# A change to a kernel

A Trainium2 kernel in raw Bass. Each change is traced through the code before it is run; then its result is given, and at the end why.

## The inputs

From the reference program:

~~~python
kernel_name = 'mk_conv_seq_d2_conv_nhwc512_17ea09'
~~~

The reference program's inputs, by name, type and shape:

~~~text
x: float32 [8, 32, 32, 512]
L0_conv_gn_scale: float32 [512]
L0_conv_gn_bias: float32 [512]
L0_conv_w_qkv: float32 [512, 1536]
L0_conv_b_qkv: float32 [1536]
L0_conv_w_out: float32 [512, 512]
L0_conv_b_out: float32 [512]
L1_conv_ln_g: float32 [512]
L1_conv_ln_b: float32 [512]
L1_conv_wq: float32 [512, 512]
L1_conv_bq: float32 [512]
L1_conv_wv: float32 [512, 512]
L1_conv_bv: float32 [512]
L1_conv_dw_w: float32 [512, 1, 7, 7]
L1_conv_dw_b: float32 [512]
L1_conv_pw_w: float32 [2, 512, 1, 1]
L1_conv_mq_w: float32 [512, 512]
L1_conv_mq_b: float32 [512]
L1_conv_mk_w: float32 [512, 512]
L1_conv_mk_b: float32 [512]
L1_conv_mv_w: float32 [512, 512]
L1_conv_mv_b: float32 [512]
L1_conv_mo_w: float32 [512, 512]
L1_conv_mo_b: float32 [512]
L1_conv_mlp_w: float32 [512, 512]
L1_conv_mlp_b: float32 [512]
~~~

## The kernel

This version passes the check below. Parts that the changes do not touch are left out, as marked.

~~~python
from contextlib import ExitStack
import concourse.bass as bass
from concourse import mybir
F32 = mybir.dt.float32
F32R = mybir.dt.float32r
U32 = mybir.dt.uint32
ACT = mybir.ActivationFunctionType
ALU = mybir.AluOpType
AX = mybir.AxisListType.X
P = 128
B = 8
TOK = 1024
C = 512
CT = C // P
TT = TOK // P
# ... lines 16 to 28 left out
        self.nc, self.at, self.end = nc, start, end
    def take(self, name, shape, dt=F32):
        size = 4
        for n in shape[1:]:
            size *= n
        size = (size + 31) // 32 * 32
        assert self.at + size <= self.end, (name, self.at + size - self.end)
        t = self.nc.alloc_sbuf_tensor_at(name, shape, dt, offset=self.at)
        self.at += size
        return t
def raw(ap):
    return ap.bitcast(F32)
# ... lines 41 to 51 left out
def layer0(nc, x, gn_scale, gn_bias, w_qkv, b_qkv, w_out, b_out, x2, n_images=B):
# ... lines 53 to 57 left out
    with ExitStack() as ctx:
        def sem(name):
            return ctx.enter_context(nc.semaphore("a_" + name))
        ps = ctx.enter_context(nc.psum_tensor("a_ps", [P, 8, 512], F32))
# ... lines 62 to 69 left out
        vec = R.take("a_vec", [P, 20])
# ... lines 71 to 91 left out
        S = Region(nc, split, SB_END)
# ... lines 93 to 103 left out
        W = Region(nc, v_at, v_at + 32768)
        wq_raw = W.take("a_wq_raw", [P, CT, 3 * C])
        wo_raw = W.take("a_wo_raw", [P, CT, C])
        W = Region(nc, work, split)
        rows = W.take("a_rows", [20, P])
        bo_raw = W.take("a_bo_raw", [P, C])
        bv_wide = W.take("a_bv_wide", [P, CT, P])
        wq_ld, wo_ld, wql_ok = [sem(f"s_wq{k}") for k in range(CT)], sem("s_wo"), sem("s_wql")
        ld, cst, spl, pe_s, chn = sem("s_ld"), sem("s_cst"), sem("s_spl"), sem("s_pe"), sem("s_chn")
# ... lines 113 to 117 left out
        st_ok, st_ps, var_ok, rstd_ok = sem("st_ok"), sem("st_ps"), sem("var_ok"), sem("rstd_ok")
        chain = sem("chain")
        xn_ok, xh_ok, xl_ok = sem("xn_ok"), sem("xh_ok"), sem("xl_ok")
# ... lines 121 to 126 left out
        cleared = [*x_ld, *r_ld, o_st, *s_ld, xt_ps, xt_sb, bn_ok, bn_ag, st_ok, st_ps, var_ok, rstd_ok, chain,
                   xn_ok, xh_ok, xl_ok, pr_ps, qk_sb, vh_ok, vl_ok, staged, score, max_ok, exp_ok, tr_ps, ph_ok,
# ... lines 129 to 142 left out
        mv = small[:, 8:16].rearrange("p (c m) -> p c m", m=2)
# ... lines 144 to 147 left out
        def keep_tile(act, t):
            return act.activation(xt[:, :, t * P:(t + 1) * P], ps[:, t % 4, :].rearrange("p (c n) -> p c n", c=CT),
                                  ACT.Copy)
# ... lines 151 to 155 left out
        def moments(dve, link, p):
            dve.wait_ge(bn_ok, 2 * CT * (p + 1))
            for c in range(CT):
                dve.bn_aggr(mv[:, c, :], bn[:, c, :, :].rearrange("p s k -> p (s k)")).then_inc(bn_ag, 1)
            dve.wait_ge(bn_ag, CT * (p + 1))
            link(dve.tensor_tensor(small[:, 16:20], mv[:, :, 0], mv[:, :, 0], ALU.mult))
            dve.tensor_copy(small[:, 0:4], mv[:, :, 0]).then_inc(st_ok, 1)
            dve.tensor_tensor(small[:, 4:8], small[:, 16:20], mv[:, :, 1], ALU.add).then_inc(st_ok, 1)
        def variance(dve, link, p):
# ... lines 165 to 167 left out
            link(dve.tensor_tensor(small[:, 28:32], small[:, 24:28], small[:, 28:32], ALU.subtract))
            dve.tensor_scalar(small[:, 28:32], small[:, 28:32], 0.0, 1e-6, ALU.max, ALU.add).then_inc(var_ok, 1)
        def affine(dve, link, p):
            dve.wait_ge(rstd_ok, p + 1)
            link(dve.tensor_tensor(small[:, 32:36], small[:, 32:36], vec[:, 0:4], ALU.mult))
            link(dve.tensor_tensor(small[:, 36:40], small[:, 20:24], small[:, 32:36], ALU.mult))
            link(dve.tensor_tensor(small[:, 36:40], vec[:, 4:8], small[:, 36:40], ALU.subtract))
# ... lines 175 to 177 left out
        def high(act, c):
            return act.activation(xh[:, c, :], xt[:, c, :], ACT.Copy)
        def low(dve, c):
            return dve.tensor_tensor(xl[:, c, :], xt[:, c, :], raw(xh[:, c, :]), ALU.subtract)
        def project(pe, g, chunks=range(CT)):
            kind, m, s = groups[g]
            for k in chunks:
# ... lines 185 to 190 left out
                for e, (a, b) in enumerate(pairs):
# ... lines 192 to 195 left out
        def early(pe, p):
            for k in range(CT):
                pe.wait_ge(xh_ok, CT * p + k + 1)
                pe.wait_ge(xl_ok, CT * p + k + 1)
# ... lines 200 to 204 left out
        with nc.Block() as block:
# ... lines 206 to 217 left out
            def _(pool):
# ... lines 219 to 230 left out
                pool.tensor_tensor(small[:, 32:36], small[:, 28:32], neg_half[:], ALU.pow).then_inc(rstd_ok, 1)
            @block.scalar
            def _(act):
# ... lines 234 to 236 left out
                for k in range(CT):
                    act.wait_ge(wq_ld[k], 16)
                    act.activation(wqh[:, k, :], wq_raw[:, k, :], ACT.Copy).then_inc(spl, 1)
                    act.wait_ge(xn_ok, k + 1)
                    high(act, k).then_inc(xh_ok, 1)
                act.wait_ge(wo_ld, 32)
                act.activation(woh[:], wo_raw[:], ACT.Copy).then_inc(spl, 1)
            @block.tensor
            def _(pe):
# ... lines 246 to 252 left out
                pe.transpose(ps[:, 4, 0:20], rows[:], ident[0:20, 0:20]).then_inc(pe_s, 1)
# ... lines 254 to 260 left out
                mm.then_inc(pe_s, 1)
# ... lines 262 to 264 left out
            def _(dve):
# ... lines 266 to 273 left out
                dve.wait_ge(pe_s, 1)
                dve.tensor_copy(vec[:], ps[:, 4, 0:20]).then_inc(chn, 1)
                dve.wait_ge(chn, 1)
                dve.tensor_scalar(bq[:], vec[:, 8:12], QSCALE, None, ALU.mult).then_inc(chn, 1)
                dve.tensor_copy(bv_wide[:], vec[:, 16:20].unsqueeze(2).to_broadcast([P, CT, P])).then_inc(chn, 1)
# ... lines 279 to 282 left out
                for k in range(CT):
                    dve.wait_ge(spl, k + 1)
                    dve.tensor_tensor(wql[:, k, :], wq_raw[:, k, :], raw(wqh[:, k, :]), ALU.subtract)\
                       .then_inc(wql_ok, 1)
                    dve.wait_ge(xh_ok, k + 1)
                    low(dve, k).then_inc(xl_ok, 1)
                dve.wait_ge(spl, CT + 1)
                dve.tensor_tensor(wol[:], wo_raw[:], raw(woh[:]), ALU.subtract).then_inc(chn, 1)
                dve.wait_ge(pe_s, 2)
# ... lines 292 to 294 left out
        EACH.update({s.num: CT for s in (bn_ag, xn_ok, xh_ok, xl_ok)})
        EACH.update({st_ok.num: 2, st_ps.num: 1, var_ok.num: 1, rstd_ok.num: 1})
# ... lines 297 to 305 left out
        def sync_image(sp, r):
            at = counted(r)
            more = r + 1 < n_images
            def copies(h):
# ... lines 310 to 313 left out
                for half in range(2):
                    rows_ = slice(HD * half, HD * half + HD)
                    sp.dma_start(raw(qs[rows_, j, :]), qk[own_half(h), p, :]).then_inc(s_ld[j], 16)
                    sp.dma_start(raw(kl[rows_, j, :]), qk[own_half(h), CT + p, :]).then_inc(s_ld[j], 16)
# ... lines 318 to 353 left out
        def tensor_image(pe, r):
# ... lines 355 to 401 left out
            def output(b, part):
# ... lines 403 to 409 left out
                for kt in range(4 * part, 4 * part + 4):
                    for e, q_ in enumerate((ph, pl)):
# ... lines 412 to 415 left out
            def out_tile(t):
# ... lines 417 to 425 left out
                for k in range(CT):
# ... lines 427 to 432 left out
                    for e, (a, b) in enumerate(((ah[k][:, n], woh[:, k, :]), (ah[k][:, n], wol[:, k, :]),
# ... lines 434 to 461 left out
        def scalar_image(act, r):
            at = counted(r)
            more = r + 1 < n_images
            def evict(g):
# ... lines 466 to 471 left out
                if kind == "v":
                    act.activation(v[:, :, m, 0:HD], by_head(ps[:, g % 8, :]), ACT.Copy).then_inc(vh_ok, 1)
# ... lines 474 to 476 left out
                else:
                    act.activation(qk[:, m, s * HALF:(s + 1) * HALF], ps[:, g % 8, :], ACT.Identity,
                                   bias=vec[:, 8 + m:9 + m]).then_inc(qk_sb, 1)
            for g in range(len(groups) - LATE):
                evict(g)
            for i_ in range(U + 7):
                if 6 <= i_ <= U + 4 and i_ % 2 == 0:
# ... lines 484 to 488 left out
                    act.activation(fold_t[own_half(h), :], ps[other_half(h), 6 + b % 2, 0:256], ACT.Copy)\
                        .then_inc(fold_cp, 1)
                if 2 <= i_ < U + 2:
                    u = i_ - 2
                    b = u // 2
                    for g in range(2):
# ... lines 495 to 498 left out
                        act.activation(ph[:, b % 2, 4 * g:4 * g + 4, (u % 2) * P:(u % 2 + 1) * P],
                                       ps[:, 4 + n % 2, :].rearrange("p (k q) -> p k q", k=4),
                                       ACT.Copy).then_inc(ph_ok, 1)
# ... lines 502 to 510 left out
                if i_ in SPLIT_AT:
                    c, n = SPLIT_AT[i_]
                    act.wait_ge(att_ok, at(att_ok, 2 * NB * (c + 1) if c < CT - 1 else U // 2 - NB + (i_ - U) // 2 + 1))
                    act.activation(ah[c][:, n], qk[:, c, n], ACT.Copy).then_inc(ah_ok, 1)
            if more:
# ... lines 516 to 518 left out
                for c in range(CT):
                    act.wait_ge(xn_ok, at(xn_ok, CT + c + 1))
                    high(act, c).then_inc(xh_ok, 1)
        def vector_image(dve, r):
# ... lines 523 to 528 left out
            for g, (kind, m, s) in enumerate(groups):
                if kind == "v":
                    dve.wait_ge(vh_ok, at(vh_ok, m + 1))
                    dve.tensor_tensor(v[:, :, m, HD:P], by_head(ps[:, g % 8, :]), raw(v[:, :, m, 0:HD]),
                                      ALU.subtract).then_inc(vl_ok, 1)
            for i_ in range(U + 7):
# ... lines 535 to 546 left out
                if 2 <= i_ < U + 2:
                    u = i_ - 2
                    b = u // 2
                    for g in range(2):
# ... lines 551 to 553 left out
                        dve.tensor_tensor(pl[here], ps[:, 4 + n % 2, :].rearrange("p (k q) -> p k q", k=4),
                                          raw(ph[here]), ALU.subtract).then_inc(pl_ok, 1)
# ... lines 556 to 558 left out
                if i_ in SPLIT_AT:
                    c, n = SPLIT_AT[i_]
                    dve.wait_ge(ah_ok, at(ah_ok, list(SPLIT_AT).index(i_) + 1))
                    dve.tensor_tensor(al[c][:, n], qk[:, c, n], raw(ah[c][:, n]), ALU.subtract)\
# ... lines 563 to 567 left out
            def split(c):
                dve.wait_ge(xh_ok, at(xh_ok, CT + c + 1))
                low(dve, c).then_inc(xl_ok, 1)
# ... lines 571 to 597 left out
        def gpsimd_image(pool, r):
            at = counted(r)
            more = r + 1 < n_images
            def stage(h, parts):
                j, n = h % 2, STAGE * h
                hi = kh[:, j, :]
                if 0 in parts:
                    pool.wait_ge(s_ld[j], at(s_ld[j], 64 * (h // 2 + 1)))
                    pool.tensor_scalar(hi, raw(qs[:, j, :]), 1.0, 0.0, ALU.mult, ALU.add).then_inc(staged, 1)
                    pool.wait_ge(staged, at(staged, n + 1))
                    pool.tensor_tensor(qs[HD:P, j, :], raw(qs[HD:P, j, :]), raw(hi[HD:P, :]), ALU.subtract)\
                        .then_inc(staged, 1)
                    pool.wait_ge(staged, at(staged, n + 2))
                if 1 in parts:
                    pool.tensor_scalar(qs[0:HD, j, :], raw(hi[0:HD, :]), 1.0, 0.0, ALU.mult, ALU.add)\
                        .then_inc(staged, 1)
                    pool.wait_ge(staged, at(staged, n + 3))
                    pool.tensor_scalar(hi, raw(kl[:, j, :]), 1.0, 0.0, ALU.mult, ALU.add).then_inc(staged, 1)
                    pool.wait_ge(staged, at(staged, n + 4))
                if 2 in parts:
                    pool.tensor_tensor(kl[:, j, :], raw(kl[:, j, :]), raw(hi), ALU.subtract).then_inc(staged, 1)
# ... lines 619 to 634 left out
            for t in range(TT):
                pool.wait_ge(r_ld[t], at(r_ld[t], 16))
                pool.tensor_tensor(tok[t], tok[t], bout[:], ALU.add).then_inc(res_ok, 1)
                if more and t == POWER_AT:
                    pool.wait_ge(res_ok, at(res_ok, t + 1))
                    pool.wait_ge(var_ok, at(var_ok, 2))
                    pool.tensor_tensor(small[:, 32:36], small[:, 28:32], neg_half[:], ALU.pow)\
                        .then_inc(rstd_ok, 1)
                    pool.wait_ge(rstd_ok, at(rstd_ok, 2))
# ... lines 644 to 664 left out
        first_nums = [s.num for s in (*wq_ld, wo_ld, wql_ok, ld, cst, spl, pe_s, chn)]
        assert max(first_nums) + 1 == min(nums) and len(first_nums) == min(nums) - min(first_nums)
        nc.all_engine_barrier(sems_to_clear=range(min(first_nums), max(nums) + 1))
def layer1(nc, x2, ln_g, ln_b, wq, bq, wv, bv, dw_w, dw_b, pw_w, mq_w, mq_b, mk_w, mk_b, mv_w, mv_b,
# ... lines 669 to 692 left out
    act_taps = [(d, j) for d, (x, y) in enumerate(PAIRS) for j in range(1, POOL_TAPS[y])]
    pe_taps = [(c, n) for c in range(CT) for n in range(first_pe[c], KS * KS)]
    pe_upto = [sum(e[0] <= c for e in pe_taps) for c in range(CT)]
    with ExitStack() as ctx:
        def sem(name):
            return ctx.enter_context(nc.semaphore("b_" + name))
        ps = ctx.enter_context(nc.psum_tensor("b_ps", [P, 8, 512], F32))
        R = Region(nc, SB_START, SB_END)
        names = ("wq", "wqm", "wvk", "wvv", "mo", "mlp")
        wh = {n: R.take(f"b_{n}_hi", [P, CT, C], F32R) for n in names}
        wl = {n: R.take(f"b_{n}_lo", [P, CT, C], F32R) for n in names}
        ident = R.take("b_ident", [P, P])
        lng = R.take("b_lng", [P, C])
        lnb = R.take("b_lnb", [P, C])
        bqw = R.take("b_bqw", [P, C])
        bmo = R.take("b_bmo", [P, C])
        bmlp = R.take("b_bmlp", [P, C])
        refs = R.take("b_refs", [P, 2, NS])
        ref = R.take("b_ref", [P, 2, KT])
        pos = R.take("b_pos", [P, 2, KT])
        low_at = R.take("b_low_at", [P, 2, KT])
        row_at = R.take("b_row_at", [P, KT])
        idx = R.take("b_idx", [P, 2, KT], U32)
        near = R.take("b_near", [P, 2, 2, KT])
        share = R.take("b_share", [P, 2, 2, KT])
        vec = R.take("b_vec", [P, 40])
        dww = R.take("b_dww", [P, CT, KS * KS])
        bqm = R.take("b_bqm", [P, CT])
        bkm = R.take("b_bkm", [P, CT])
        bvm = R.take("b_bvm", [P, CT])
        neg_half = R.take("b_neg_half", [P, CT])
        bn = R.take("b_bn", [P, TT, 6])
        mv = R.take("b_mv", [P, TT, 2])
        rstd = R.take("b_rstd", [P, TT])
        nbn = R.take("b_nbn", [P, TT, 6])
        zmv = R.take("b_zmv", [P, TT, 2])
        zrs = R.take("b_zrs", [P, TT])
        znm = R.take("b_znm", [P, TT])
        znb = R.take("b_znb", [P, TT])
        neg_max = R.take("b_neg_max", [P, U * QG])
        row_sum = R.take("b_row_sum", [P, U * QG])
        row_inv = R.take("b_row_inv", [P, U * QG])
        x_at = R.at
        xs = R.take("b_xs", [P, TT, C])
        q_at = R.at
        qh = R.take("b_qh", [P, CT, TOK], F32R)
        ql = R.take("b_ql", [P, CT, TOK], F32R)
        l_at = R.at
        xh, xl, ln = [], [], []
        for s in range(2):
            if s == 0:
                xh.append(R.take(f"b_xh{s}", [P, CT, C], F32R))
            ln.append(Region(nc, R.at, SB_END).take(f"b_ln{s}", [P, CT, C]))
            xl.append(R.take(f"b_xl{s}", [P, CT, C], F32R))
            if s == 1:
                xh.append(R.take(f"b_xh{s}", [P, CT, C], F32R))
        t_at = R.at
        assert t_at + 16384 <= SB_END
        E = Region(nc, q_at, l_at)
        qpad = E.take("b_qpad", [P, CT, PADW * PADW])
        prod = E.take("b_prod", [P, PRODUCTS, NS])
        own = E.take("b_own", [P, 2, NS])
        E = Region(nc, t_at, SB_END)
        acc = E.take("b_acc", [P, CT, NS])
        o = E.take("b_o", [P, CT, NS])
        diag = E.take("b_diag", [P, DIAGS, P])
        E = Region(nc, t_at, SB_END)
        ith = E.take("b_it_hi", [P, KT, 2, NK], F32R)
        itl = E.take("b_it_lo", [P, KT, 2, NK], F32R)
        it = E.take("b_it", [P, KT, C])
        gt = Region(nc, x_at, q_at).take("b_gt", [P, KT, 2, 2 * C])
        E = Region(nc, x_at, q_at)
        kch = E.take("b_kc_hi", [P, CT, NK], F32R)
        kcl = E.take("b_kc_lo", [P, CT, NK], F32R)
        vh = E.take("b_v_hi", [P, KT, C], F32R)
        vl = E.take("b_v_lo", [P, KT, C], F32R)
        E = Region(nc, l_at, t_at)
        qs = E.take("b_qs", [P, SLOTS, TOK], F32R)
        kh = E.take("b_kh", [P, SLOTS, NK], F32R)
        kl = E.take("b_kl", [P, SLOTS, NK], F32R)
        prob = E.take("b_prob", [P, 2, QG, NK])
        E = Region(nc, t_at, SB_END)
        ph = E.take("b_ph", [P, 2, KT, 512], F32R)
        pl = E.take("b_pl", [P, 2, KT, 512], F32R)
        z = Region(nc, l_at + 16384, t_at).take("b_z", [P, TT, C])
        E = Region(nc, t_at, SB_END)
        zn = E.take("b_zn", [P, 2, C])
        zh = E.take("b_zh", [P, 2, CT, P], F32R)
# ... lines 781 to 787 stand in the diff
        wide = W.take("b_wide", [P, 2, CT, P])
        bo_raw = W.take("b_bo_raw", [P, C])
        bm_raw = W.take("b_bm_raw", [P, C])
        assert W.at <= SB_END
        x_ld = [sem(f"x_ld{t}") for t in range(TT)]
        z_ld = [sem(f"z_ld{t}") for t in range(TT)]
        s_ld = [sem(f"s_ld{j}") for j in range(SLOTS)]
        o_st = [sem(f"o_st{j}") for j in range(2)]
        g_ld = [sem(f"g_ld{j}") for j in range(2 * KT)]
        (bn_ok, bn_ag, var_ok, rstd_ok, ln1, ln_ok, xh_ok, xl_ok, pad_ok, q_ps, q_sb, dg_ok, dg_used, tap, ptap, prod_ok,
         gelu_ok, qh_ps, qh_sb, ql_sb, off_ps, tanh_ok, pos_ok, idx_ok, near_ok, share_ok, it_ok, ih_ok, il_ok, k_ps, k_sb,
         kl_sb, v_ps, vh_ok, vl_ok, score, max_ok, exp_ok, inv_ok, sc_ok, tr_ps, ph_ok, pl_ok, av_ps, ah_ok, al_ok,
         mo_ps, z1_ok, z_ok, zvar, zrstd, zn_ok, nb_ok, zt_ps, zh_ok, zl_ok, ml_ps, y_ok, ge_ok, out_ok, chain) = singles = [
            sem(n) for n in (
                "bn_ok bn_ag var_ok rstd_ok ln1 ln_ok xh_ok xl_ok pad_ok q_ps q_sb dg_ok dg_used tap ptap prod_ok "
                "gelu_ok qh_ps qh_sb ql_sb off_ps tanh_ok pos_ok idx_ok near_ok share_ok it_ok ih_ok il_ok k_ps k_sb "
                "kl_sb v_ps vh_ok vl_ok score max_ok exp_ok inv_ok sc_ok tr_ps ph_ok pl_ok av_ps ah_ok al_ok "
                "mo_ps z1_ok z_ok zvar zrstd zn_ok nb_ok zt_ps zh_ok zl_ok ml_ps y_ok ge_ok out_ok chain").split()]
        nums = [s.num for s in [*x_ld, *z_ld, *s_ld, *o_st, *g_ld, *singles]]
        assert sorted(nums) == list(range(min(nums), max(nums) + 1))
        ld, cst, hi_ok, lo_ok, pe_s, chn = (sem("s_" + n) for n in ("ld", "cst", "hi", "lo", "pe", "chn"))
        wt_sb, mlp_hi = sem("s_wt"), sem("s_mlp_hi")
        mo_hi, w_ld = sem("s_mo_hi"), {n: sem("s_" + n) for n in raws}
        N_LD = 15
        def centre(dve, t):
            return dve.scalar_tensor_tensor(ln[t // 4][:, t % 4, :], xs[:, t, :], mv[:, t, 0:1], lng[:],
                                            ALU.subtract, ALU.mult)
        def scale(dve, t):
            here = ln[t // 4][:, t % 4, :]
            return dve.scalar_tensor_tensor(here, here, rstd[:, t:t + 1], lnb[:], ALU.mult, ALU.add)
        def high(act, t):
            return act.activation(xh[t // 4][:, t % 4, :], ln[t // 4][:, t % 4, :], ACT.Copy)
        def low(dve, t):
            return dve.tensor_tensor(xl[t // 4][:, t % 4, :], ln[t // 4][:, t % 4, :], raw(xh[t // 4][:, t % 4, :]),
                                     ALU.subtract)
        def three(pe, bank, left, right, first, last):
            (lh, ll), (rh, rl) = left, right
            for e, (a, b) in enumerate(((lh, rh), (lh, rl), (ll, rh))):
                mm = pe.matmul(bank, a, b, start=first and e == 0, stop=last and e == 2)
            return mm
        Q_BANK = (0, 1, 6, 7, 4, 5, 2, 3)
        def project(pe, s, c, k):
            n = slice(c * P, (c + 1) * P)
            return three(pe, ps[:, Q_BANK[4 * s + c], :], (xh[s][:, k, n], xl[s][:, k, n]),
                         (wh["wq"][:, k, :], wl["wq"][:, k, :]), k == 0, k == CT - 1)
        def prepared(dve, t, n):
            centre(dve, t).then_inc(ln1, 1)
            dve.wait_ge(ln1, n)
            scale(dve, t).then_inc(ln_ok, 1)
        with nc.Block() as block:
            @block.sync
            def _(sp):
                for n, w in (("wq", wq), ("wv", wv)):
                    sp.dma_start(raws[n][:], w.rearrange("(t p) n -> p t n", p=P)).then_inc(w_ld[n], 16)
                for n, vv in enumerate((bq, bv, mq_b, mk_b, mv_b)):
                    sp.dma_start(rows[4 * n:4 * n + 4, :], vv.rearrange("(t p) -> t p", p=P)).then_inc(ld, 16)
                sp.dma_start(rows[20:28, :], pw_w.rearrange("k (t p) -> (k t) p", p=P)).then_inc(ld, 16)
                sp.dma_start(rows[28:32, :], dw_b.rearrange("(t p) -> t p", p=P)).then_inc(ld, 16)
                sp.dma_start(rows[32:36, :], ln_g.rearrange("(t p) -> t p", p=P)).then_inc(ld, 16)
                sp.dma_start(rows[36:40, :], ln_b.rearrange("(t p) -> t p", p=P)).then_inc(ld, 16)
                sp.dma_start(dww[:], dw_w.rearrange("(t p) k -> p t k", p=P)).then_inc(ld, 16)
                for d, s in ((lng, ln_g), (lnb, ln_b), (bqw, bq), (bo_raw, mo_b), (bm_raw, mlp_b)):
                    sp.dma_start(d[:], s.partition_broadcast(P)).then_inc(ld, 16)
                for n, w in (("mq", mq_w), ("mk", mk_w), ("mv", mv_w)):
                    sp.dma_start(raws[n][:], w.rearrange("(t p) n -> p t n", p=P)).then_inc(w_ld[n], 16)
                for t in range(TT):
                    sp.dma_start(xs[:, t, :], x2[0, t * P:(t + 1) * P, :]).then_inc(x_ld[t], 16)
                for n, w in (("mo", mo_w), ("mlp", mlp_w)):
                    sp.dma_start(raws[n][:], w.rearrange("(t p) n -> p t n", p=P)).then_inc(w_ld[n], 16)
                sp.wait_ge(ld, N_LD * 16)
            @block.gpsimd
            def _(pool):
                make_identity(pool, ident, cst)
                pool.memset(neg_half[:], -0.5).then_inc(cst, 1)
                pool.wait_ge(cst, 3)
                pool.iota(refs[:, 0, :], [[1, GRID], [0, GRID]], base=0, channel_multiplier=0,
                          allow_small_or_imprecise_dtypes=True).then_inc(cst, 1)
                pool.wait_ge(cst, 4)
                pool.iota(refs[:, 1, :], [[0, GRID], [1, GRID]], base=0, channel_multiplier=0,
                          allow_small_or_imprecise_dtypes=True).then_inc(cst, 1)
                pool.wait_ge(cst, 5)
                for s in range(2):
                    here = slice(4 * s, 4 * s + 4)
# ... lines 871 to 876 stand in the diff
                act.wait_ge(w_ld["wq"], 16)
                act.activation(wh["wq"][:], raws["wq"][:], ACT.Copy).then_inc(hi_ok, 1)
                for t in range(4):
                    act.wait_ge(ln_ok, t + 1)
                    high(act, t).then_inc(xh_ok, 1)
# ... lines 882 to 888 stand in the diff
                        act.wait_ge(w_ld["mlp"], 16)
                        act.wait_ge(chn, 1)
# ... lines 891 to 899 stand in the diff
                for w, n in enumerate(("wq", "wv")):
                    pe.wait_ge(w_ld[n], 16)
                    for k in range(CT):
                        for j in range(CT):
                            mm = pe.transpose(ps[:, 4 * w + k, j * P:(j + 1) * P],
                                              raws[n][:, j, k * P:(k + 1) * P], ident[:])
                        mm.then_inc(pe_s, 1)
                pe.wait_ge(wt_sb, 8)
                pe.wait_ge(ld, N_LD * 16)
                pe.transpose(ps[:, 0, 0:40], rows[:], ident[0:40, 0:40]).then_inc(pe_s, 1)
                for g in range(12):
                    n, wt, m = products[g // 4]
# ... lines 912 to 924 stand in the diff
                for c in range(CT):
                    for k in range(CT):
# ... lines 927 to 938 stand in the diff
                        mm = pe.transpose(ps[:, 4, (KT * c + st) * P:(KT * c + st + 1) * P],
                                          refs[:, c, st * P:(st + 1) * P], ident[:])
                mm.then_inc(pe_s, 1)
                pe.wait_ge(chn, 8)
                pe.wait_ge(w_ld["mo"], 16)
                pe.wait_ge(w_ld["mlp"], 16)
                for g, m in enumerate(("mo", "mlp")):
                    for k in range(CT):
                        mm = pe.matmul(ps[:, 2 + g, :], wide[:, g, k, :], raws[m][:, k, :], start=k == 0,
                                       stop=k == CT - 1)
                mm.then_inc(pe_s, 1)
            @block.vector
            def _(dve):
                for g in range(8):
                    dve.wait_ge(pe_s, g + 1)
                    dve.tensor_copy((wqt if g < 4 else wvt)[:, g % 4, :], ps[:, g, :]).then_inc(wt_sb, 1)
                dve.wait_ge(pe_s, 9)
                dve.tensor_copy(vec[:], ps[:, 0, 0:40]).then_inc(chn, 1)
                dve.wait_ge(hi_ok, 1)
                dve.tensor_tensor(wl["wq"][:], raws["wq"][:], raw(wh["wq"][:]), ALU.subtract).then_inc(wt_sb, 1)
                for s in range(2):
                    for t in range(4 * s, 4 * s + 4):
                        dve.wait_ge(x_ld[t], 16)
                        dve.bn_stats(bn[:, t, :], xs[:, t, :]).then_inc(bn_ok, 1)
                    for t in range(4 * s, 4 * s + 4):
                        dve.wait_ge(bn_ok, t + 1)
                        dve.bn_aggr(mv[:, t, :], bn[:, t, :]).then_inc(bn_ag, 1)
                    dve.wait_ge(bn_ag, 4 * s + 4)
                    dve.tensor_scalar(rstd[:, 4 * s:4 * s + 4], mv[:, 4 * s:4 * s + 4, 1], 1e-5, None, ALU.add)\
                       .then_inc(var_ok, 1)
                dve.wait_ge(wt_sb, 9)
                for t in range(4):
                    centre(dve, t).then_inc(ln1, 1)
                dve.wait_ge(rstd_ok, 1)
                for t in range(4):
                    dve.wait_ge(ln1, t + 1)
                    scale(dve, t).then_inc(ln_ok, 1)
                for t in range(4):
                    dve.wait_ge(xh_ok, t + 1)
                    low(dve, t).then_inc(xl_ok, 1)
# ... lines 979 to 986 stand in the diff
                        for k in range(CT):
                            dve.wait_ge(mlp_hi, k + 1)
                            dve.scalar_tensor_tensor(wl["mlp"][:, k, :], raws["mlp"][:, k, :], vec[:, 32 + k:33 + k],
                                                     raw(wh["mlp"][:, k, :]), ALU.mult, ALU.subtract).then_inc(wt_sb, 1)
                dve.wait_ge(cst, 5)
# ... lines 992 to 1015 stand in the diff
        OFF_BANK = 1
        K_BANK = (6, 7, 2, 3)
        V_BANK = (6, 7)
        MO_BANK = (0, 1, 6)
        STATS_AT = {1: (0,), 2: (1, 2), 3: (3,), 4: (4, 5), 5: (6, 7)}
        POWER_AT = (3, 5)
        LN_AT = {4: (0,), 5: (1,), 6: (2,), 7: (3, 4), 8: (5,), 9: (6,), 10: (7,)}
        LOW_AT = {5: (0,), 6: (1,), 7: (2,), 8: (3,), 9: (4,), 10: (5,), 11: (6, 7)}
        EACH = {s.num: 8 for s in (bn_ok, bn_ag, ln1, ln_ok, xh_ok, xl_ok, q_ps, q_sb, qh_ps, qh_sb, ql_sb, mo_ps,
                                   z1_ok, z_ok, zvar, zrstd, zn_ok, nb_ok, zt_ps, zh_ok, zl_ok, ml_ps, y_ok, ge_ok, out_ok)}
        EACH[zvar.num] = 2 * TT
        EACH.update({s.num: 4 for s in (pad_ok, gelu_ok, k_ps, k_sb, kl_sb)})
        EACH.update({s.num: 2 for s in (var_ok, rstd_ok, idx_ok, share_ok, ih_ok, il_ok, v_ps, vh_ok, vl_ok)})
        EACH.update({s.num: U for s in (score, max_ok, inv_ok, av_ps, ah_ok, al_ok)})
        EACH.update({s.num: KT * U for s in (tr_ps, ph_ok, pl_ok)})
        EACH.update({s.num: QG * U for s in (exp_ok, sc_ok)})
        EACH.update({s.num: 16 for s in (*x_ld, *z_ld, *g_ld)})
        EACH.update({s.num: 192 for s in s_ld})
        EACH.update({s.num: 64 for s in o_st})
        EACH.update({dg_ok.num: len(pe_taps), dg_used.num: len(pe_taps), tap.num: len(taps), ptap.num: sum(pool_ops), prod_ok.num: len(act_taps), off_ps.num: 1,
                     tanh_ok.num: 1, pos_ok.num: 7, near_ok.num: 4, it_ok.num: 4 * KT})
        steps = [0]
        def window(c, n):
            dy, dx = n // KS, n % KS
            return qpad[:, c, :].rearrange("p (y x) -> p y x", x=PADW)[
                :, dy:dy + 2 * GRID - 1:2, dx:dx + 2 * GRID - 1:2]
        def grid(ap):
            return ap.rearrange("p (y x) -> p y x", x=GRID)
        def pool_count(d, j, n):
            return sum(pool_ops[:d]) + (min(n, 2) if j == 0 else 3 * j - 1 + n)
        def counted(r):
            return lambda sem, n: r * EACH[sem.num] + n
        def sync_image(sp, r):
            at = counted(r)
            more = r + 1 < n_images
            def q_copies(h):
                j = h % SLOTS
                sp.dma_start(raw(qs[0:HD, j, :]), raw(qh[own_half(h), h // 2, :])).then_inc(s_ld[j], 16)
                sp.dma_start(raw(qs[HD:P, j, :]), raw(ql[own_half(h), h // 2, :])).then_inc(s_ld[j], 16)
            def k_copies(h):
                j = h % SLOTS
                for half in range(2):
                    rows_ = slice(HD * half, HD * half + HD)
                    sp.dma_start(raw(kh[rows_, j, :]), raw(kch[own_half(h), h // 2, :])).then_inc(s_ld[j], 16)
                    sp.dma_start(raw(kl[rows_, j, :]), raw(kcl[own_half(h), h // 2, :])).then_inc(s_ld[j], 16)
            sp.wait_ge(qh_ps, at(qh_ps, CT))
            for h in range(SLOTS):
                sp.wait_ge(qh_sb, at(qh_sb, CT + h // 2 + 1))
                sp.wait_ge(ql_sb, at(ql_sb, CT + h // 2 + 1))
                q_copies(h)
            sp.wait_ge(qh_ps, at(qh_ps, 2 * CT))
            for h in range(SLOTS):
                sp.wait_ge(k_sb, at(k_sb, h // 2 + 1))
                sp.wait_ge(kl_sb, at(kl_sb, h // 2 + 1))
                k_copies(h)
            sp.wait_ge(qh_sb, at(qh_sb, 2 * CT))
            sp.wait_ge(ql_sb, at(ql_sb, 2 * CT))
            sp.wait_ge(k_sb, at(k_sb, CT))
            sp.wait_ge(kl_sb, at(kl_sb, CT))
            for h in range(SLOTS, NH):
                sp.wait_ge(score, at(score, GR * (h - SLOTS + 1)))
                q_copies(h)
                k_copies(h)
            sp.wait_ge(score, at(score, U))
            for t in range(TT):
                if t == TT // 2:
                    sp.wait_ge(tr_ps, at(tr_ps, KT * U))
                sp.dma_start(z[:, t, :], x2[r, t * P:(t + 1) * P, :]).then_inc(z_ld[t], 16)
            if more:
                sp.wait_ge(av_ps, at(av_ps, U))
                for t in range(TT):
                    sp.dma_start(xs[:, t, :], x2[r + 1, t * P:(t + 1) * P, :]).then_inc(x_ld[t], 16)
            for t in range(TT):
                sp.wait_ge(out_ok, at(out_ok, t + 1))
                sp.dma_start(out[r, t * P:(t + 1) * P, :], ot[:, t % 2, :]).then_inc(o_st[t % 2], 16)
            if not more:
                for t in range(2):
                    sp.wait_ge(o_st[t], at(o_st[t], 16 * (TT // 2)))
        def tensor_image(pe, r):
            at = counted(r)
            more = r + 1 < n_images
            def projection(s, c):
                for k in range(CT):
                    if c == 0:
                        pe.wait_ge(xh_ok, at(xh_ok, 8 * (1 - s) + 4 * s + k + 1))
                        pe.wait_ge(xl_ok, at(xl_ok, 8 * (1 - s) + 4 * s + k + 1))
# ... lines 1102 to 1107 left out
            def queries(groups):
                for g in groups:
# ... lines 1110 to 1118 left out
                    for k in range(CT):
                        mm = three(pe, ps[:, QH_BANK[g], :], (wh["wqm"][:, k, n], wl["wqm"][:, k, n]),
                                   (xh[s][:, k, :], xl[s][:, k, :]), k == 0, k == CT - 1)
                    mm.then_inc(qh_ps, 1)
            for e, (c, n) in enumerate(pe_taps):
# ... lines 1124 to 1132 left out
            for st in range(KT):
                for k in range(CT):
                    if st == 0:
                        pe.wait_ge(gelu_ok, at(gelu_ok, k + 1))
                    mm = pe.matmul(ps[:, OFF_BANK, 2 * st:2 * st + 2], o[:, k, st * P:(st + 1) * P],
                                   vec[:, 20:28].rearrange("p (c k) -> p c k", c=2)[:, :, k],
# ... lines 1139 to 1141 left out
            for st in range(KT):
                pe.wait_ge(ih_ok, at(ih_ok, st + 1))
                pe.wait_ge(il_ok, at(il_ok, st + 1))
                for m in range(CT):
# ... lines 1146 to 1149 left out
                    for e in range(2):
                        f = 2 * e + st
                        mm = three(pe, ps[:, K_BANK[m], 0:NK], (wh["wvk"][:, f, n], wl["wvk"][:, f, n]),
# ... lines 1153 to 1155 left out
            def values(v, part):
# ... lines 1157 to 1160 left out
                for f in (2 * part, 2 * part + 1):
                    e, st = f // 2, f % 2
                    mm = three(pe, ps[:, V_BANK[v], :], (ith[:, st, e, n], itl[:, st, e, n]),
                               (wh["wvv"][:, f, :], wl["wvv"][:, f, :]), f == 0, f == 3)
# ... lines 1165 to 1211 left out
            def mixed(t, chunks):
# ... lines 1213 to 1215 left out
                for k in chunks:
# ... lines 1217 to 1220 left out
                    mm = three(pe, ps[:, MO_BANK[t % 3], :], (qh[:, k, n], ql[:, k, n]),
                               (wh["mo"][:, k, :], wl["mo"][:, k, :]), k == 0, k == CT - 1)
# ... lines 1223 to 1243 left out
            for t in range(TT + 3):
# ... lines 1245 to 1255 left out
                if t >= 3:
# ... lines 1257 to 1260 left out
                    for k in range(CT):
                        mm = three(pe, ps[:, 4 + u % 2, :], (zh[:, u % 2, k, :], zl[:, u % 2, k, :]),
                                   (wh["mlp"][:, k, :], wl["mlp"][:, k, :]), k == 0, k == CT - 1)
# ... lines 1264 to 1269 left out
        def scalar_image(act, r):
            at = counted(r)
            more = r + 1 < n_images
            def diagonal(e):
                c, n = pe_taps[e]
                act.activation(diag[:, e % DIAGS, :], ident[:], ACT.Copy, scale=dww[:, c, n:n + 1])\
# ... lines 1276 to 1283 left out
            def product(a):
# ... lines 1285 to 1289 left out
                act.activation(grid(prod[:, a % PRODUCTS, :]), window(y, j), ACT.Copy, scale=dww[:, y, j:j + 1])\
# ... lines 1291 to 1299 left out
            for c in range(CT):
                act.wait_ge(tap, at(tap, taps_upto[c]))
                act.activation(o[:, c, :], acc[:, c, :], ACT.Gelu, bias=vec[:, 28 + c:29 + c]).then_inc(gelu_ok, 1)
# ... lines 1303 to 1318 left out
            def parted(st):
                act.wait_ge(it_ok, at(it_ok, 4 * st + 4))
                act.activation(ith[:, st, :, :], it[:, st, :].rearrange("p (r e) -> p e r", e=2), ACT.Copy)\
# ... lines 1322 to 1332 left out
            def values(r):
                act.wait_ge(v_ps, at(v_ps, r + 1))
                act.activation(vh[:, r, :], ps[:, V_BANK[r], :], ACT.Copy).then_inc(vh_ok, 1)
            def output(u):
                h, g = u // GR, u % GR
                act.wait_ge(av_ps, at(av_ps, u + 1))
                act.activation(qh[own_half(h), h // 2, g * 512:(g + 1) * 512],
                               ps[own_half(h), 6 + u % 2, :], ACT.Copy).then_inc(ah_ok, 1)
            def transposes(u):
                for kt in range(KT):
# ... lines 1343 to 1346 left out
                    act.activation(ph[:, u % 2, kt, :], ps[:, 4 + kt, :], ACT.Copy).then_inc(ph_ok, 1)
# ... lines 1348 to 1366 left out
            def next_high(w):
                act.wait_ge(ln_ok, at(ln_ok, 8 + w + 1))
                if w >= 4:
                    act.wait_ge(out_ok, at(out_ok, w + 1))
                high(act, w).then_inc(xh_ok, 1)
            for t in range(TT + 3):
                if 2 <= t < TT + 2:
# ... lines 1374 to 1377 left out
                    act.activation(zh[:, u % 2, :, :], ps[:, 2 + u % 2, :].rearrange("p (k q) -> p k q", k=CT),
                                   ACT.Copy).then_inc(zh_ok, 1)
                if t < TT:
                    act.wait_ge(zrstd, at(zrstd, t + 1))
                    act.activation(znb[:, t:t + 1], znm[:, t:t + 1], ACT.Copy, scale=zrs[:, t:t + 1])\
# ... lines 1383 to 1393 left out
        def vector_image(dve, r):
# ... lines 1395 to 1435 left out
            def query(g):
# ... lines 1437 to 1439 left out
                dve.scalar_tensor_tensor(ql[here].rearrange("p (c s) -> p s c", s=2)[:, s, :],
                                         ps[:, QH_BANK[g], :], bqm[:, m:m + 1],
                                         raw(qh[here]).rearrange("p (c s) -> p s c", s=2)[:, s, :],
                                         ALU.add, ALU.subtract).then_inc(ql_sb, 1)
# ... lines 1444 to 1451 left out
            dve.tensor_scalar(low_at[:], pos[:], 0.5, 0.0, ALU.subtract, ALU.max).then_inc(pos_ok, 1)
# ... lines 1453 to 1455 left out
            dve.tensor_scalar(low_at[:], low_at[:], WHOLE, None, ALU.subtract).then_inc(pos_ok, 1)
# ... lines 1457 to 1463 left out
            dve.tensor_tensor(near[:, 0], pos[:], low_at[:], ALU.subtract).then_inc(near_ok, 1)
            dve.wait_ge(near_ok, at(near_ok, 1))
            dve.tensor_scalar(near[:, 1], near[:, 0], 1.0, None, ALU.subtract).then_inc(near_ok, 1)
# ... lines 1467 to 1484 left out
            def parted(st):
                dve.wait_ge(ih_ok, at(ih_ok, st + 1))
                dve.tensor_tensor(itl[:, st, :, :], it[:, st, :].rearrange("p (r e) -> p e r", e=2),
                                  raw(ith[:, st, :, :]), ALU.subtract).then_inc(il_ok, 1)
# ... lines 1489 to 1499 left out
            for m in range(CT):
                dve.wait_ge(k_sb, at(k_sb, m + 1))
                dve.scalar_tensor_tensor(kcl[:, m, :], ps[:, K_BANK[m], 0:NK], bkm[:, m:m + 1],
                                         raw(kch[:, m, :]), ALU.add, ALU.subtract).then_inc(kl_sb, 1)
            def values(r):
                dve.wait_ge(vh_ok, at(vh_ok, r + 1))
                dve.tensor_tensor(vl[:, r, :], ps[:, V_BANK[r], :], raw(vh[:, r, :]), ALU.subtract)\
                       .then_inc(vl_ok, 1)
            def output(u):
# ... lines 1509 to 1511 left out
                dve.tensor_tensor(ql[here], ps[own_half(h), 6 + u % 2, :], raw(qh[here]), ALU.subtract)\
# ... lines 1513 to 1522 left out
            def transposes(u):
                for kt in range(KT):
                    dve.wait_ge(ph_ok, at(ph_ok, KT * u + kt + 1))
                    dve.tensor_tensor(pl[:, u % 2, kt, :], ps[:, 4 + kt, :], raw(ph[:, u % 2, kt, :]),
                                      ALU.subtract).then_inc(pl_ok, 1)
# ... lines 1528 to 1539 left out
            def next_low(w):
                dve.wait_ge(xh_ok, at(xh_ok, 8 + w + 1))
                low(dve, w).then_inc(xl_ok, 1)
            def next_ln(w):
                dve.wait_ge(rstd_ok, at(rstd_ok, 2 + w // 4 + 1))
                if w >= 4:
                    dve.wait_ge(out_ok, at(out_ok, w - 3))
                prepared(dve, w, at(ln1, 8 + w + 1))
            for t in range(TT + 4):
# ... lines 1549 to 1557 left out
                if 2 <= t < TT + 2:
                    u = t - 2
                    dve.wait_ge(zh_ok, at(zh_ok, u + 1))
                    dve.tensor_tensor(zl[:, u % 2, :, :], ps[:, 2 + u % 2, :].rearrange("p (k q) -> p k q", k=CT),
                                      raw(zh[:, u % 2, :, :]), ALU.subtract).then_inc(zl_ok, 1)
                if more:
                    for w in STATS_AT.get(t, ()):
# ... lines 1565 to 1567 left out
                        dve.bn_aggr(mv[:, w, :], bn[:, w, :]).then_inc(bn_ag, 1)
                        if w % 4 == 3:
                            dve.wait_ge(bn_ag, at(bn_ag, 8 + w + 1))
                            dve.tensor_scalar(rstd[:, w - 3:w + 1], mv[:, w - 3:w + 1, 1], 1e-5, None, ALU.add)\
# ... lines 1572 to 1582 left out
        def gpsimd_image(pool, r):
# ... lines 1584 to 1591 left out
            for d, (x, y) in enumerate(PAIRS):
# ... lines 1593 to 1631 left out
            for t in range(TT + 3):
# ... lines 1633 to 1639 left out
                if more and t in POWER_AT:
# ... lines 1641 to 1643 left out
                    pool.tensor_tensor(rstd[:, here], rstd[:, here], neg_half[:], ALU.pow).then_inc(rstd_ok, 1)
                    pool.wait_ge(rstd_ok, at(rstd_ok, 2 + s + 1))
# ... lines 1646 to 1682 left out
def build(nc, a, out, n_images=B):
# ... lines 1684 to 1686 left out
    l1 = {n: a["L1_conv_" + n] for n in ("ln_g", "ln_b", "wq", "bq", "wv", "bv", "dw_w", "dw_b", "pw_w", "mq_w", "mq_b",
# ... lines 1688 to 1705 left out
~~~

## The check

Each version is built for the chip and then run in the instruction-level simulator with its race detector on. The run must end, and the outputs must be finite and agree with the reference within bounds. A version can fail by a data race, a semaphore race, a deadlock, NaN or inf, wrong values, a read of memory that it has not written, or a refusal by the build. The simulator fills memory that was never written with NaN and refuses most reads of bytes that still belong to an earlier tile. The race detector takes semaphore waits and drains, with what follows from them, as order. Queue order serves between TensorE's matmuls and transposes, except in the row-tile case below; on another engine it does not order a compute instruction's write after an earlier compute instruction's read, whatever the distance. It also counts as data races, when nothing orders them, two engines on one PSUM bank and 32-partition quadrant, reads included; two matmuls from different row tiles of one tiling mode into one bank and quadrant; and two Pool instructions in which different Q7 cores both read or both write the same 16 partitions, the cores being counted from each operand's start partition. A wait on an engine's compute instruction covers its earlier compute instructions. Most reads of SBUF or PSUM bytes last written under another tensor's name are refused, padding included.

## Change 1, to the kernel above

~~~diff
--- before.py
+++ after.py
@@ -781,7 +781,7 @@
         zl = E.take("b_zl", [P, 2, CT, P], F32R)
         ot = E.take("b_ot", [P, 2, C])
         W = Region(nc, q_at, SB_END)
-        raws = {n: W.take(f"b_{n}_raw", [P, CT, C]) for n in ("mq", "mk", "mv", "mo", "wq", "wv", "mlp")}
+        raws = {n: W.take(f"b_{n}_raw", [P, CT, C]) for n in ("mlp", "mk", "mv", "mo", "wq", "wv", "mq")}
         wqt = W.take("b_wq_t", [P, CT, C])
         wvt = W.take("b_wv_t", [P, CT, C])
         rows = W.take("b_rows", [40, P])
@@ -871,6 +871,8 @@
                     pool.wait_ge(var_ok, s + 1)
                     pool.tensor_tensor(rstd[:, here], rstd[:, here], neg_half[:], ALU.pow).then_inc(rstd_ok, 1)
                     pool.wait_ge(rstd_ok, s + 1)
+            FUSE_BANK = (0, 1, 2, 3, 4, 6, 7)
+            BIAS_AT = (0, 4, 4)
             products = (("wqm", wqt, "mq"), ("wvk", wvt, "mk"), ("wvv", wvt, "mv"))
             @block.scalar
             def _(act):
@@ -882,7 +884,11 @@
                 for g in range(12):
                     n, j = products[g // 4][0], g % 4
                     act.wait_ge(pe_s, 9 + g + 1)
-                    act.activation(wh[n][:, j, :], ps[:, g % 8, :], ACT.Copy).then_inc(hi_ok, 1)
+                    act.activation(wh[n][:, j, :], ps[:, FUSE_BANK[g % 7], :], ACT.Copy).then_inc(hi_ok, 1)
+                    if g == 5:
+                        for t in range(4, TT):
+                            act.wait_ge(ln_ok, t + 1)
+                            high(act, t).then_inc(xh_ok, 1)
                     if g == 3:
                         act.wait_ge(w_ld["mo"], 16)
                         act.activation(wh["mo"][:], raws["mo"][:], ACT.Copy).then_inc(mo_hi, 1)
@@ -891,9 +897,6 @@
                         for k in range(CT):
                             act.activation(wh["mlp"][:, k, :], raws["mlp"][:, k, :], ACT.Copy,
                                            scale=vec[:, 32 + k:33 + k]).then_inc(mlp_hi, 1)
-                for t in range(4, TT):
-                    act.wait_ge(ln_ok, t + 1)
-                    high(act, t).then_inc(xh_ok, 1)
             @block.tensor
             def _(pe):
                 pe.wait_ge(cst, 2)
@@ -912,13 +915,16 @@
                     j = g % 4
                     pe.wait_ge(chn, 1)
                     pe.wait_ge(w_ld[m], 16)
-                    if g >= 8:
-                        pe.wait_ge(lo_ok, g - 7)
+                    if g >= 7:
+                        pe.wait_ge(lo_ok, g - 6)
                     for k in range(CT):
-                        mm = pe.matmul(ps[:, g % 8, :], wt[:, k, j * P:(j + 1) * P], raws[m][:, k, :],
+                        pe.matmul(ps[:, FUSE_BANK[g % 7], :], wt[:, k, j * P:(j + 1) * P], raws[m][:, k, :],
+                                  start=k == 0, stop=k == CT - 1)
+                        mm = pe.matmul(ps[:, 5, g:g + 1], raws[m][:, k, j * P:(j + 1) * P],
+                                       vec[:, BIAS_AT[g // 4] + k:BIAS_AT[g // 4] + k + 1],
                                        start=k == 0, stop=k == CT - 1)
                     mm.then_inc(pe_s, 1)
-                pe.wait_ge(lo_ok, 10)
+                pe.wait_ge(lo_ok, 9)
                 pe.wait_ge(wt_sb, 9)
                 pe.wait_ge(xh_ok, 4)
                 pe.wait_ge(xl_ok, 4)
@@ -927,12 +933,6 @@
                         mm = project(pe, 0, c, k)
                     mm.then_inc(q_ps, 1)
                 pe.wait_ge(lo_ok, 12)
-                for g, (at, m) in enumerate(((0, "mq"), (4, "mk"), (4, "mv"))):
-                    for j in range(CT):
-                        for k in range(CT):
-                            mm = pe.matmul(ps[:, 5, 4 * g + j:4 * g + j + 1], raws[m][:, k, j * P:(j + 1) * P],
-                                           vec[:, at + k:at + k + 1], start=k == 0, stop=k == CT - 1)
-                mm.then_inc(pe_s, 1)
                 pe.wait_ge(chn, 3)
                 for c in range(2):
                     for st in range(KT):
@@ -979,8 +979,17 @@
                 for g in range(12):
                     n, j = products[g // 4][0], g % 4
                     dve.wait_ge(hi_ok, 1 + g + 1)
-                    dve.tensor_tensor(wl[n][:, j, :], ps[:, g % 8, :], raw(wh[n][:, j, :]), ALU.subtract)\
+                    dve.tensor_tensor(wl[n][:, j, :], ps[:, FUSE_BANK[g % 7], :], raw(wh[n][:, j, :]), ALU.subtract)\
                        .then_inc(lo_ok, 1)
+                    if g == 4:
+                        dve.wait_ge(rstd_ok, 2)
+                        dve.wait_ge(pe_s, 13)
+                        for t in range(4, TT):
+                            prepared(dve, t, t + 1)
+                    if g == 6:
+                        for t in range(4, TT):
+                            dve.wait_ge(xh_ok, t + 1)
+                            low(dve, t).then_inc(xl_ok, 1)
                     if g == 3:
                         dve.wait_ge(mo_hi, 1)
                         dve.tensor_tensor(wl["mo"][:], raws["mo"][:], raw(wh["mo"][:]), ALU.subtract).then_inc(wt_sb, 1)
@@ -992,24 +1001,18 @@
                 dve.tensor_scalar(refs[:], refs[:], 0.5, 2.0 / GRID, ALU.add, ALU.mult).then_inc(chn, 1)
                 dve.wait_ge(chn, 2)
                 dve.tensor_scalar(refs[:], refs[:], -1.0, None, ALU.add).then_inc(chn, 1)
-                dve.wait_ge(pe_s, 22)
+                dve.wait_ge(pe_s, 21)
                 for g, (dst, at) in enumerate(((bqm, 8), (bkm, 12), (bvm, 16))):
                     dve.tensor_tensor(dst[:], ps[:, 5, 4 * g:4 * g + 4], vec[:, at:at + 4], ALU.add).then_inc(chn, 1)
                 dve.wait_ge(chn, 6)
                 dve.tensor_copy(wide[:, 0], bvm[:].unsqueeze(2).to_broadcast([P, CT, P])).then_inc(chn, 1)
                 dve.tensor_copy(wide[:, 1], vec[:, 36:40].unsqueeze(2).to_broadcast([P, CT, P])).then_inc(chn, 1)
-                dve.wait_ge(pe_s, 23)
+                dve.wait_ge(pe_s, 22)
                 dve.tensor_copy(ref[:], ps[:, 4, :].rearrange("p (c s n) -> p c s n", c=2, s=KT)[:, :, :, 0])\
                    .then_inc(chn, 1)
-                dve.wait_ge(pe_s, 24)
+                dve.wait_ge(pe_s, 23)
                 dve.tensor_tensor(bmo[:], ps[:, 2, :], bo_raw[:], ALU.add).then_inc(chn, 1)
                 dve.tensor_tensor(bmlp[:], ps[:, 3, :], bm_raw[:], ALU.add).then_inc(chn, 1)
-                dve.wait_ge(rstd_ok, 2)
-                for t in range(4, TT):
-                    prepared(dve, t, t + 1)
-                for t in range(4, TT):
-                    dve.wait_ge(xh_ok, t + 1)
-                    low(dve, t).then_inc(xl_ok, 1)
         nc.all_engine_barrier()
         QUERY_BEHIND = (0, 2, 3)
         QH_BANK = (4, 5, 0, 7, 2, 3, 4, 5)
~~~

### Trace

1. The hunks in order.
 - Hunk 1 swaps `mlp` and `mq` in the `raws` dictionary, which moves two raw weight buffers and the numbering of `w_ld`.
 - Hunk 2 adds `FUSE_BANK` and `BIAS_AT`.
 - Hunk 3 makes ACT read `FUSE_BANK[g % 7]` and runs `high` for t=4..7 at g==5.
 - Hunk 4 removes the late `high` loop.
 - Hunk 5 changes the PE fusion loop: seven banks, lo_ok wait `g - 6` from g=7, one bias column per g into bank 5, and lo_ok 9 instead of 10 before the projection.
 - Hunk 6 removes the bias block and its pe_s increment.
 - Hunk 7 makes DVE read the new banks, with `prepared` at g==4 and `low` at g==6 for t=4..7.
 - Hunk 8 lowers pe_s waits 22, 23, 24 to 21, 22, 23 and removes the late LN block with its rstd_ok wait.

2. Addresses. Each raw is 4*512*4 = 8192 B. `qh` and `ql` take 16384 B each, so l_at = q_at+32768. The new order gives mlp at +0, mk +8192, mv +16384, mo +24576, wq +32768, wv +40960, mq +49152, wqt +57344, wvt +65536. In terms of l_at: wq raw is xh0, wv raw is ln0/xl0, mq raw (l_at+16384) is ln1/xl1, and wqt (l_at+24576) is xh1. wvt starts at l_at+32768 = t_at, just past xh1. All raws have one size, so the total is unchanged.

3. Is mq raw free when DVE writes ln1 at g==4? Its readers are the main and bias matmuls of g=0..3. pe_s counts 8 transposed groups, then the vec transpose at 9, then g at 10+g. `dve.wait_ge(pe_s, 13)` is therefore g=3. The increment sits on the last bias matmul, which covers the earlier PE work. The removed bias block read mq raw after lo_ok 12, but those reads now lie inside g=0..3. The load of mq precedes them through `pe.wait_ge(w_ld[m], 16)`. DVE itself never reads mq raw, so there is no same-engine write after read. This closes.

4. Is wqt free when ACT writes xh1 at g==5? It is read only by g=0..3. ACT has waited for pe_s 9+5+1 = 15 by then. wvt, still in use for g=4..11, starts at t_at and is untouched. This closes.

5. mlp raw now lies at q_at. It is read by ACT at g==3, by DVE at g==3 and by the late `wide` matmul. The first-block tensors written early (xh0, ln0, ln1, xh1) all start at or above l_at. qh, ql and the qpad group are used by the image functions, behind `nc.all_engine_barrier()`. The old late wait on pe_s 24 also protected mlp raw from ln1, but that overlap no longer exists.

6. Inputs of `prepared(dve, t, t + 1)`. The statistics for t=4..7 are finished by `dve.wait_ge(bn_ag, 4 * s + 4)` with s=1. rstd is ready by `rstd_ok` 2. lng and lnb are ordered through PE's `ld` wait and then pe_s 9. ln1 stands at 4 after the first tiles; centre for t=4 makes it 5, and the wait is for 5, up to 8 at t=7. ln_ok then reaches 8.

7. `low` at g==6 writes xl1 over ln1, at identical addresses for each t. ACT's reads are covered by `dve.wait_ge(xh_ok, t + 1)`. DVE's own `scale` is covered by ln_ok, then ACT, then xh_ok. Bytes read as `b_ln1` were last written as `b_ln1`: a tile t slice of xl overwrites only slice t, and each `low` reads its own slice. This closes.

8. Can the queues lock up? At g=4, ACT increments hi_ok to 6. DVE g=4 waits for hi_ok 6, rstd_ok 2 (Pool needs only var_ok 2, given earlier) and pe_s 13. ACT g=5 needs pe_s 15, and PE has no lo_ok wait below g=7. ACT increments hi_ok to 7, then waits ln_ok 5..8, which DVE supplies inside g=4 before needing hi_ok 7. DVE g=6 needs hi_ok 8, given after ACT's xh_ok 8, so its xh_ok waits are already met. PE g=7 needs lo_ok 1 and g=11 needs lo_ok 5, both available from DVE's progress. The mo and mlp pieces at g==3 wait only for loads, chn 1 and each other. No cycle exists.

9. Bank reuse. g=0..6 take banks 0,1,2,3,4,6,7 and g=7..11 take 0,1,2,3,4. g=7 reuses g=0's bank and waits lo_ok 1; g=11 reuses g=4's and waits lo_ok 5. DVE's read follows ACT's through hi_ok, so both readers are finished. Bank 0 held the vec transpose, read before chn 1, for which PE waits. ACT and DVE on one bank are kept apart by hi_ok.

10. Does lo_ok 9 suffice before `project(pe, 0, c, k)`? `Q_BANK` gives 0, 1, 6, 7. Their last fusion users are g=7, 8, 5, 6, so g=8 is the latest and lo_ok 9 is exact. Bank 4 for the refs transposes was last used by g=11, and banks 2 and 3 by g=9 and 10; PE waits lo_ok 12 before all three.

11. Bank 5. The initial transposes used it, and DVE's copies are covered by `pe.wait_ge(wt_sb, 8)`. After that only the bias columns write it, until DVE reads after pe_s 21. Does interleaving two accumulation groups damage either? The Trainium skill's PSUM page says a starting matmul clears written-bits over the whole bank and touched quadrants, but not data, and another bank is outside it. Main groups lie in another bank. In bank 5 only one column accumulates at once: column g finishes k=3 before column g+1 starts. Finished columns keep their data.

12. Are the bias values the same? g = 4*product + j equals the old `4 * g + j`. `BIAS_AT` gives 0,4,4, matching the old tuple. The operands `raws[m][:, k, j * P:(j + 1) * P]` and one vec column keep shape and dtype, and vec is ready by chn 1. DVE reads columns 0:4, 4:8, 8:12, all written.

13. Totals: pe_s reaches 9+12 = 21, refs makes 22 and the wide group 23. The three DVE waits match. chn is unchanged: vec 1, refs 2 and 3, biases 4..6, wide 7 and 8, which PE's chn 8 uses. DVE reads bank 5 while PE may be in 0,1,6,7 or 4. Then bank 4 is read after pe_s 22 while PE is in 2 and 3.

14. PE's xh_ok 4 and xl_ok 4 waits may now see up to 8. Each semaphore is raised by one in-order engine, ACT and DVE respectively, so the first four increments always belong to t=0..3. The final counts are still 8 each at the barrier, as the image formulas expect.

15. Weighing: no fault was found. The riskiest access is DVE's early write of ln1 over mq raw, closed by `dve.wait_ge(pe_s, 13)` together with the move of the mq bias matmuls into g=0..3. The second is ACT's xh1 over wqt, closed by its pe_s 15 wait. The forecast is that the version passes.

Verdict before the run: it passes the check (chance of passing: 94 in 100).

### Result

The version passed the check. It also gave the right result on a Trainium2 chip.

## Why change 1 passed

A near version failed with a data race:

~~~text
PsumBankConflict: PSUM bank conflict (core 0): DVE READ(b_ps) and the earlier PE WRITE(b_ps) both use PSUM bank 5, partitions 0-31, and nothing orders them: the earlier instruction is PE instruction #13710 and engine DVE is only synchronized with PE instructions through #13709.
Prior Instruction I-32594 :  PE Matmult out=[dt.float32@b_ps_set+2571:[[4096, 128], [1, 1]]] in=[dt.float32@b_vec_32261_set+7:[[40, 128], [1, 1]], dt.float32@b_mv_raw_32314_set+1920:[[2048, 128], [1, 128]]] start_tensor_calc=False stop_tensor_calc=True tile_size=(128, 128) tile_position=(0, 0) 
[cut]
~~~

From that version to this one:

~~~diff
--- before.py
+++ after.py
@@ -919,8 +919,9 @@
                         pe.wait_ge(lo_ok, g - 6)
                     for k in range(CT):
-                        mm = pe.matmul(ps[:, FUSE_BANK[g % 7], :], wt[:, k, j * P:(j + 1) * P], raws[m][:, k, :],
+                        pe.matmul(ps[:, FUSE_BANK[g % 7], :], wt[:, k, j * P:(j + 1) * P], raws[m][:, k, :],
+                                  start=k == 0, stop=k == CT - 1)
+                        mm = pe.matmul(ps[:, 5, g:g + 1], raws[m][:, k, j * P:(j + 1) * P],
+                                       vec[:, BIAS_AT[g // 4] + k:BIAS_AT[g // 4] + k + 1],
                                        start=k == 0, stop=k == CT - 1)
-                        pe.matmul(ps[:, 5, g:g + 1], raws[m][:, k, j * P:(j + 1) * P],
-                                  vec[:, BIAS_AT[g // 4] + k:BIAS_AT[g // 4] + k + 1], start=k == 0, stop=k == CT - 1)
                     mm.then_inc(pe_s, 1)
                 pe.wait_ge(lo_ok, 9)
~~~

The easiest place to break is the reuse of `pe_s` for the bias columns. The removed block carried its own increment, so bank 5 is now published only by the fusion loop. For the wait of 21 to cover every column, `mm.then_inc(pe_s, 1)` must sit on the last matmul of g=11. This version assigns `mm` to the matmul into `ps[:, 5, g:g + 1]`. The g=11 increment takes `pe_s` to 21, and `dve.wait_ge(pe_s, 21)` then covers all twelve columns.

The near version assigned `mm` to the main matmul and issued the bias matmul after it. Its message fits g=11, k=3. Output offset 2571 is 5*512+11, `b_vec` offset 7 is 4+3, and `b_mv_raw` offset 1920 is 3*512+384. DVE was synchronized only through #13709, while the write was #13710. The rule comes from the check: a wait on an engine's compute instruction covers its earlier compute instructions, not later ones. It also counts a PE write and a DVE read in one bank and quadrant as a conflict.

The moved buffers hold too. mq raw, now under ln1, is last read at g=3. wqt, under xh1, is last read at g=3, before ACT's wait for 15. mlp raw at `q_at` lies clear of ln1.

The trace in hindsight. The forecast was right. Step 3 decided it, by noting that the increment sits on the last bias matmul, and step 13 counted the reader's wait of 21. Neither step tied the two together for column 11, which is the exact fault of the near version.

Step 15 credits `dve.wait_ge(pe_s, 13)`. The wait is sufficient but redundant: at g=4 DVE has already waited for hi_ok 6, and ACT gives that only after pe_s 14. The result settles the doubts over lock-up, bank reuse, `lo_ok` 9, and the clearing of written-bits in bank 5. The chip run also gave the right result. No step rested on left-out lines.

To carry over. When a block with its own semaphore increment is folded into another loop, check that the loop's increment is attached to the last matmul issued in each trip, and test the final trip against the first reader of every bank the loop writes.
